# A change to a kernel

A Trainium2 kernel in raw Bass. Each change is traced through the code before it is run; then its result is given, and at the end why.

## The inputs

From the reference program:

~~~python
kernel_name = 'mk_seq_postln_d1_jaxref_r8_1c47c1'
_drawn_inputs = setup_inputs
def setup_inputs(seed: int=0):
    np.random.seed(seed)
    _w = jnp.asarray
    def _L0_attn_setup():
        import jax, jax.numpy as jnp
        import numpy as np
        NUM_HEADS = 16
        WINDOW_SIZE = 32
        key = jax.random.key(seed)
        ks = jax.random.split(key, 5)
        B, S, H = (2, 256, 128)
        scale = 0.02
        return {'x': jax.random.normal(ks[0], (B, S, H), dtype=jnp.float32), 'Wq': jax.random.normal(ks[1], (H, H), dtype=jnp.float32) * scale, 'bq': jnp.zeros((H,), dtype=jnp.float32), 'Wk': jax.random.normal(ks[2], (H, H), dtype=jnp.float32) * scale, 'bk': jnp.zeros((H,), dtype=jnp.float32), 'Wv': jax.random.normal(ks[3], (H, H), dtype=jnp.float32) * scale, 'bv': jnp.zeros((H,), dtype=jnp.float32), 'Wo': jax.random.normal(ks[4], (H, H), dtype=jnp.float32) * scale, 'bo': jnp.zeros((H,), dtype=jnp.float32)}
    _L0_attn_in = _L0_attn_setup()
    def _L0_ffn_setup():
        import jax, jax.numpy as jnp
        import numpy as np
        D = 128
        H = 512
        E = 8
        TOPK = 2
        CAP_F = 1.25
        key = jax.random.key(seed)
        ks = jax.random.split(key, 6)
        sc = 0.02
        return {'x': jax.random.normal(ks[0], (4, 256, D), jnp.float32), 'Wg': jax.random.normal(ks[1], (D, E), jnp.float32) * sc, 'bg': jnp.zeros((E,), jnp.float32), 'W1': jax.random.normal(ks[2], (E, D, H), jnp.float32) * sc, 'W2': jax.random.normal(ks[3], (E, D, H), jnp.float32) * sc, 'W3': jax.random.normal(ks[4], (E, H, D), jnp.float32) * sc}
    _L0_ffn_in = _L0_ffn_setup()
    _d = {'L0_attn_x': _L0_attn_in['x'], 'L0_attn_Wq': _L0_attn_in['Wq'], 'L0_attn_bq': _L0_attn_in['bq'], 'L0_attn_Wk': _L0_attn_in['Wk'], 'L0_attn_bk': _L0_attn_in['bk'], 'L0_attn_Wv': _L0_attn_in['Wv'], 'L0_attn_bv': _L0_attn_in['bv'], 'L0_attn_Wo': _L0_attn_in['Wo'], 'L0_attn_bo': _L0_attn_in['bo'], 'L0_ffn_Wg': _L0_ffn_in['Wg'], 'L0_ffn_bg': _L0_ffn_in['bg'], 'L0_ffn_W1': _L0_ffn_in['W1'], 'L0_ffn_W2': _L0_ffn_in['W2'], 'L0_ffn_W3': _L0_ffn_in['W3']}
    _x0 = _d['L0_attn_x']
    _d['L0_attn_x'] = jax.random.normal(jax.random.fold_in(jax.random.key(seed), 1), (4, 512, 128), dtype=_x0.dtype)
    del _x0
    return _d
def setup_inputs(seed=0):
    import zlib
    import numpy as np
    out = dict(_drawn_inputs(seed))
    spreads = {'L0_attn_bq': (0.0, 0.8),
     'L0_attn_bk': (0.0, 0.8),
     'L0_attn_bv': (0.0, 0.379),
     'L0_attn_bo': (0.0, 0.1),
     'L0_ffn_bg': (0.0, 0.8)}
    factors = {'L0_attn_Wq': 8.0,
     'L0_attn_Wk': 8.0,
     'L0_attn_Wv': 6.36,
     'L0_ffn_Wg': 8.0,
     'L0_ffn_W1': 8.0,
     'L0_ffn_W2': 8.0,
     'L0_ffn_W3': 8.0}
    for name, (base, spread) in spreads.items():
        noise = np.random.default_rng([zlib.crc32(name.encode()), seed]).standard_normal(out[name].shape)
        drawn = base * np.exp(spread * noise) if base else spread * noise
        out[name] = jnp.asarray(drawn.astype(out[name].dtype))
    for name, factor in factors.items():
        out[name] = (out[name] * factor).astype(out[name].dtype)
    return out
~~~

## The kernel

This version passes the check below. Parts that the changes do not touch are left out, as marked.

~~~python
from contextlib import ExitStack
import numpy as np
import concourse.bass as bass
from concourse import mybir
ALU = mybir.AluOpType
ACT = mybir.ActivationFunctionType
AX = mybir.AxisListType.X
F32 = mybir.dt.float32
F32R = mybir.dt.float32r
FP16 = mybir.dt.float16
BF16 = mybir.dt.bfloat16
I32 = mybir.dt.int32
P = 128
B, S, D = 4, 512, 128
T = B * S
NT = T // P
NH, HD = 16, 8
HG, NG = 4, 4
HALF = 16
QB, KW = 32, 64
UB = 8
UT = UB * QB
NU = T // UT
PAIRS = [(0, 2), (1, 3), (4, 6), (5, 7)]
SP = S + 2 * HALF
NTERM = 3
KR = NTERM * HG * HD
OC = 2 * HG * HD + 2
E, H, CAP = 8, 512, 320
HC = H // P
# ... lines 31 to 37 stand in the diff
SCALE = float(HD) ** -0.5
EPS = 1e-5
def constants():
# ... lines 41 to 50 left out
    half = np.zeros((P, 4 * P + QB + (S // QB) * KW), np.uint16)
# ... lines 52 to 58 left out
    for half in range(2):
        for i, pair in enumerate(PAIRS):
# ... lines 61 to 82 left out
def layer_kernel(nc, x, w_proj, b_rows, W1, W2, W3, c_half, c_aux, c_f32, c_disp, out):
    x_d = x.rearrange("b (t p) d -> b p t d", p=P)
    out_d = out.rearrange("b (t p) d -> b p t d", p=P)
    disp = nc.dram_tensor("dispatched", [E * CAP + 2 * T, ROW], F32).ap()
# ... lines 87 to 97 stand in the diff
            return ctx.enter_context(nc.semaphore(name))
        def sb(name, shape, dt, c=ctx):
            return c.enter_context(nc.sbuf_tensor(name, shape, dt))
        def ps(name, dt=F32):
            return ctx.enter_context(nc.psum_tensor(name, [P, 512], dt))
        w_hi = sb("w_hi", [P, E, 3 * H], F32R)
# ... lines 104 to 110 stand in the diff
        mv = sb("mv", [P, 4, 2], F32)
        vareps = sb("vareps", [P, 4], F32)
        rstd = sb("rstd", [P, 4], F32)
        mhalf = sb("mhalf", [P, 4], F32)
        shift = sb("shift", [P, 4], F32)
        actx = ExitStack()
        x_sb = sb("x_sb", [P, NT, D], F32, actx)
        xT_hi = sb("xT_hi", [P, 2, SP], FP16, actx)
        xT_lo = sb("xT_lo", [P, 2, SP], FP16, actx)
        wp_hi = sb("wp_hi", [P, 4, D], FP16, actx)
        wp_lo = sb("wp_lo", [P, 4, D], FP16, actx)
# ... lines 122 to 124 left out
        wg, bias = w_proj_sb[:, 4 * D:4 * D + E], w_proj_sb[:, 4 * D + E:4 * D + E + 3]
# ... lines 126 to 130 left out
        p32 = sb("p32", [P, 2, 512], F32, actx)
        p_hi = sb("p_hi", [P, 2, 512], FP16, actx)
        p_lo = sb("p_lo", [P, 2, 512], FP16, actx)
        o32 = sb("o32", [P, 2, NG * 64], F32, actx)
        o_hi = sb("o_hi", [P, 4, 2, P], FP16, actx)
        o_lo = sb("o_lo", [P, 4, 2, P], FP16, actx)
        rden = sb("rden", [P, NG, 2], F32, actx)
        rmask = sb("rmask", [P, NG, 2, HG], F32, actx)
        nmax = sb("nmax", [P, 2, UB * NG], F32, actx)
        nmax2 = sb("nmax2", [P, 2, UB * NG], BF16, actx)
        mT = sb("mT", [96, 2, P], BF16, actx)
        at_hi = sb("at_hi", [P, UT], FP16, actx)
        at_lo = sb("at_lo", [P, UT], FP16, actx)
        res = sb("res", [P, 2, D], F32, actx)
        x2T = sb("x2T", [P, S], F32, actx)
        half = sb("half", [P, 4 * P + QB + (S // QB) * KW], BF16, actx)
        identb, tri, onehot = half[:, 0:P], half[:, P:2 * P], half[0:QB, 2 * P:3 * P]
        merge = half[:, 3 * P:3 * P + QB].bitcast(FP16)
        mask = half[0:QB, 3 * P + QB:3 * P + QB + (S // QB) * KW].rearrange("j (b k) -> j b k", k=KW)
        aux = sb("aux", [96, 2, 4, NG, P], BF16, actx)
        ones = sb("ones", [P, P], BF16, actx)
# ... lines 152 to 157 left out
        label = sb("label", [P, TR, E], BF16, actx)
        seq = sb("seq", [P, TR, E], F32, actx)
        base = sb("base", [P, E], F32, actx)
        slot = sb("slot", [P, 2, TR], F32, actx)
        flat = sb("flat", [P, 2, TR], F32, actx)
        valid = sb("valid", [P, 2, TR], F32, actx)
# ... lines 164 to 170 stand in the diff
        xe = sb("xe", [P, 4, 3, ROW], F32, ectx)
        xeT_hi = sb("xeT_hi", [P, 2, CAP], F32R, ectx)
# ... lines 173 to 184 left out
        s_bank = [ps("s_bank0"), ps("s_bank1")]
        t_bank = [ps("t_bank0"), ps("t_bank1")]
        o_bank = [ps("o_bank0"), ps("o_bank1")]
        m_bank = [ps("m_bank0"), ps("m_bank1")]
        def mb(use):
            return m_bank[spare[use] % 2]
        def count(*use):
            return spare[use] + 1
        x_in = [sem(f"x_in{b}") for b in range(B)]
        wp_in, consts_in, aux_in, rows_in = map(sem, ("wp_in", "consts_in", "aux_in", "rows_in"))
        mT_rows, ret_rows = sem("mT_rows"), sem("ret_rows")
        zeroed, dram_set = sem("zeroed"), sem("dram_set")
        wp_split_hi, wp_split = sem("wp_split_hi"), sem("wp_split")
        spare_filled, spare_free = sem("spare_filled"), sem("spare_free")
# ... lines 199 to 202 left out
        qx_ve, qx_act, qx_gp = sem("qx_ve"), sem("qx_act"), sem("qx_gp")
        vx_hi_done = sem("vx_hi_done")
        s_filled, s_maxed = sem("s_filled"), sem("s_maxed")
        nmax_hi, nmax_split = sem("nmax_hi"), sem("nmax_split")
        t_filled, p32_done, p_hi_done, p_lo_done = map(sem, ("t_filled", "p32_done", "p_hi_done", "p_lo_done"))
        o_filled, o32_done, o_hi_done, o_lo_done = map(sem, ("o_filled", "o32_done", "o_hi_done", "o_lo_done"))
        at_hi_done = sem("at_hi_done")
        bo_added = sem("bo_added")
        var_done, rstd_done, x2_done, x2b_done = map(sem, ("var_done", "rstd_done", "x2_done", "x2b_done"))
        gap_done, egap_done, label_done = map(sem, ("gap_done", "egap_done", "label_done"))
        slot_done, index_done, rows_done, x2a_rows = map(sem, ("slot_done", "index_done", "rows_done", "x2a_rows"))
        sent = [sem(f"sent{i}") for i in range(len(GROUPS))]
        w_in = [sem(f"w_in{i}") for i in range(3)]
        w_hi_done, w_split = sem("w_hi_done"), sem("w_split")
# ... lines 217 to 226 left out
        def expand_wait(engine, u, half):
            engine.wait_ge(q3_in, 16 * NTERM * (u // 2 + 1))
            if u >= 2:
                engine.wait_ge(t_filled, 4 * (u - 2) + 2 * half + 2)
        def expand_aps(u, half, h):
            first = (u % 2) * UB + 4 * half
            src = q3[:, :, first * QB:(first + 4) * QB].rearrange("p g (b q) -> p g b q", q=QB)
            return src, qx[:, u % 2, :, 4 * half:4 * half + 4, h * QB:(h + 1) * QB]
# ... lines 235 to 238 left out
        def _(sp):
# ... lines 240 to 263 left out
            def w_load(n):
                e, part = divmod(n, 3)
                if n >= 3:
                    sp.wait_ge(w_split, n - 2)
                dst, src = w_raw[:, n % 3, :], (W1, W2, W3)[part][e]
                if part == 2:
                    dst, src = dst.rearrange("p (c d) -> p c d", c=HC), src.rearrange("(c p) d -> p c d", p=P)
                sp.dma_start(dst, src).then_inc(w_in[part], 16)
# ... lines 272 to 275 left out
            sp.dma_start(aux[:].rearrange("p a b c d -> p (a b c d)"), c_aux.bitcast(BF16)).then_inc(aux_in, 16)
            sp.dma_start(rows[:], b_rows.partition_broadcast(P)).then_inc(rows_in, 16)
            sp.dma_start(disp[0:E * CAP, :], c_disp).then_inc(dram_set, 16)
# ... lines 279 to 289 stand in the diff
                    parts_read(b, 0)
            for e in range(E):
                if e == 0:
                    for i, (_, n) in enumerate(GROUPS):
                        sp.wait_ge(sent[i], 16 * 2 * n)
# ... lines 295 to 308 left out
        def _(gp):
# ... lines 310 to 330 left out
            def w_split_third(n):
                e, part = divmod(n, 3)
                gp.wait_ge(w_in[part], 16 * (e + 1))
                cols = slice(part * H, (part + 1) * H)
                gp.wait_ge(w_hi_done, n + 1)
                gp.tensor_tensor(w_lo[:, e, cols], w_raw[:, n % 3, :], w_hi[:, e, cols].bitcast(F32),
                                 ALU.subtract).then_inc(w_split, 1)
            def o_low(n):
                j = n % 4
                gp.wait_ge(o_hi_done, n + 1)
                gp.tensor_tensor(o_lo[:, j].rearrange("p s (g c) -> p s g c", g=NG),
                                 o32[:, n % 2, :].rearrange("p (g s c) -> p s g c", g=NG, s=2),
                                 o_hi[:, j].rearrange("p s (g c) -> p s g c", g=NG),
                                 ALU.subtract).then_inc(o_lo_done, 1)
            steps = [1]
            def link(ins):
                steps[0] += 1
# ... lines 348 to 360 stand in the diff
                link(gp.tensor_scalar(f, pos[:, :, 0:n], -float(CAP), float(E * CAP), ALU.mult, ALU.add))
                link(gp.tensor_tensor(f, f, sl, ALU.add))
                link(gp.tensor_tensor(f, f, table(SM_FLAT), ALU.subtract))
# ... lines 364 to 371 stand in the diff
                gp.wait_ge(index_done, i + 1)
                gp.wait_ge(rows_done, i + 1)
# ... lines 374 to 384 stand in the diff
                gp.tensor_tensor(xb, xb, rows[:, 0:D].unsqueeze(1).to_broadcast([P, TR, D]), ALU.add).then_inc(bo_added, 1)
            expand(0, 0)
# ... lines 387 to 412 stand in the diff
                for j in range(3):
                    n = P if j < 2 else 64
                    gp.indirect_dma_start(
                        back, bass.IndirectOffsetOnAxis(ap=ret[0:n, e % 4, j:j + 1], axis=0),
                        ye[0:n, e % 2, j, :], None).then_inc(returned[e % 2], 16)
            for b in range(B + 1):
                if b < B:
                    gp.wait_ge(y_in[b], 32)
                    gp.tensor_tensor(y01[:, b, 0], y01[:, b, 0], y01[:, b, 1], ALU.add).then_inc(y_sum, 1)
# ... lines 422 to 429 left out
        def _(act):
            def o_high(n):
                act.wait_ge(o32_done, n + 1)
                if n % 4 == 0 and n >= 4:
                    act.wait_ge(spare_filled, count("AT", n // 4 - 1))
                act.activation(o_hi[:, n % 4].rearrange("p s (g c) -> p s g c", g=NG),
                               o32[:, n % 2, :].rearrange("p (g s c) -> p s g c", g=NG, s=2), ACT.Copy).then_inc(o_hi_done, 1)
            def prepare(what, i):
# ... lines 438 to 440 left out
                if what in "qk":
# ... lines 442 to 445 left out
                    act.activation(qk_hi[:, c, :], mb((what, i))[:, :], ACT.Identity,
                                   bias=bias[:, c:c + 1]).then_inc(qk_hi_done, 1)
                if what == "V":
                    act.wait_ge(spare_filled, count(what, i))
                    v = mb((what, i))[:, :].rearrange("p (a c) -> p a c", c=32)
                    act.activation(vx_hi[0:64, i % 2, :, 0:32], v[0:64], ACT.Copy).then_inc(vx_hi_done, 1)
                    act.activation(vx_hi[64:128, i % 2, :, 32:64], v[64:128], ACT.Copy).then_inc(vx_hi_done, 1)
            def expand(u, half):
                expand_wait(act, u, half)
                src, dst = expand_aps(u, half, 2)
                act.activation(dst, src, ACT.Copy, scale=small[0:KR, SM_ROW + 2:SM_ROW + 3]).then_inc(qx_act, 1)
            act.wait_ge(wp_in, 16)
            act.activation(wp_hi[:].rearrange("p a b -> p (a b)"), w_proj_sb[:, 0:4 * D], ACT.Copy).then_inc(wp_split_hi, 1)
            act.wait_ge(consts_in, 32)
            act.wait_ge(zeroed, 19)
            for what in ("xT", "q", "k"):
# ... lines 462 to 507 stand in the diff
            def expert_out(e):
                act.wait_ge(w3_done, HC * (e + 1))
                if e >= 2:
                    act.wait_ge(yb_filled, e - 1)
                act.activation(yT[:, e % 2, :], o_bank[e % 2][:, 0:CAP], ACT.Copy).then_inc(yT_done, 1)
# ... lines 513 to 537 left out
        def _(ve):
            steps = [0]
            def link(ins):
                steps[0] += 1
                ins.then_inc(chain, 1)
                ve.wait_ge(chain, steps[0])
# ... lines 544 to 564 left out
            def expand(u, half):
                expand_wait(ve, u, half)
                for h in range(2):
                    src, dst = expand_aps(u, half, h)
                    ve.tensor_scalar(dst, src, small[0:KR, SM_ROW + h:SM_ROW + h + 1], None, ALU.mult).then_inc(qx_ve, 1)
            def low_p(n):
                ve.wait_ge(p_hi_done, n + 1)
                if n >= 2:
                    ve.wait_ge(o_filled, n - 1)
                ve.tensor_tensor(p_lo[:, n % 2, :], p32[:, n % 2, :], p_hi[:, n % 2, :],
                                 ALU.subtract).then_inc(p_lo_done, 1)
            def normalise_first(n):
                ve.wait_ge(o_filled, n + 1)
                o = o_bank[n % 2][:, 0:NG * OC].rearrange("p (g c) -> p g c", g=NG)
                steps[0] += 1
                ve.reciprocal(rden[:], o[:, :, 64:66]).then_inc(chain, 1)
            def normalise(n):
                ve.wait_ge(chain, steps[0])
                o = o_bank[n % 2][:, 0:NG * OC].rearrange("p (g c) -> p g c", g=NG)
                link(ve.tensor_tensor(rmask[:], rden[:].unsqueeze(3).to_broadcast([P, NG, 2, HG]),
                                      small[:, SM_HEAD:SM_HEAD + HG].unsqueeze(1).unsqueeze(1).to_broadcast([P, NG, 2, HG]),
                                      ALU.mult))
                if n >= 2:
                    ve.wait_ge(o_lo_done, n - 1)
                ve.tensor_tensor(o32[:, n % 2, :].rearrange("p (g a c) -> p g a c", g=NG, a=8),
                                 o[:, :, 0:64].rearrange("p g (a c) -> p g a c", a=8),
                                 rmask[:].rearrange("p g s h -> p g (s h)").unsqueeze(3).to_broadcast([P, NG, 8, HD]),
                                 ALU.mult).then_inc(o32_done, 1)
            def route(i):
# ... lines 594 to 600 left out
                ve.tensor_tensor(g, mb(("LG", i))[:, 0:n * E].rearrange("p (t e) -> p t e", e=E),
                                 rows[:, D:D + E].unsqueeze(1).to_broadcast([P, n, E]), ALU.add).then_inc(spare_free, 1)
                ve.wait_ge(spare_free, count("LG", i))
                rev = small[:, SM_REV:SM_REV + E].unsqueeze(1).to_broadcast([P, n, E])
                for k in range(2):
# ... lines 606 to 610 left out
                    if k == 0:
                        link(ve.scalar_tensor_tensor(out=g, in0=pick[:, 0, 0:n], scalar=-3.0e38, in1=g,
                                                     op0=ALU.mult, op1=ALU.add))
                ve.tensor_tensor(label[:, 0:n], pick[:, 0, 0:n], pick[:, 1, 0:n], ALU.add).then_inc(label_done, 1)
# ... lines 615 to 621 stand in the diff
                link(ve.tensor_tensor(seq[:, 0:n], m[:, 0:n * E].rearrange("p (t e) -> p t e", e=E),
                                      base[:].unsqueeze(1).to_broadcast([P, n, E]), ALU.add))
                ve.tensor_tensor(base[:], m[:, TR * E:TR * E + E], base[:], ALU.add).then_inc(spare_free, 1)
# ... lines 625 to 631 left out
                ve.wait_ge(egap_done, i + 1)
                if i == 0:
                    ve.wait_ge(x2a_rows, 1)
                ve.wait_ge(x2b_done, i + 1)
                link(ve.tensor_scalar(wgt[:, 0, 0:n], egap[:, 0:n], 1.0, None, ALU.add))
                xa, xb = x2a[:, first:first + n, D], x2b[:, off:off + n, D]
                link(ve.reciprocal(xa, wgt[:, 0, 0:n]))
                ve.tensor_tensor(xb, xa, egap[:, 0:n], ALU.mult).then_inc(rows_done, 1)
            for what in ("xT", "q", "k"):
# ... lines 641 to 706 stand in the diff
                                 ALU.subtract).then_inc(xeT_split, 1)
                if e >= 4:
                    ve.wait_ge(returned[e % 2], 48 * ((e - 4) // 2 + 1))
                ve.wait_ge(xe_in[e % 4], 32 * (e // 4 + 1))
                ve.tensor_copy(ret[:, e % 4, 0:2], xe[:, e % 4, 0:2, D + 1]).then_inc(ret_done, 1)
                ve.tensor_copy(ret[0:64, e % 4, 2:3], xe[0:64, e % 4, 2, D + 1:D + 2]).then_inc(ret_done, 1)
# ... lines 713 to 750 left out
        def _(pe):
            def spare_bank(use):
                if spare[use] >= 2:
                    pe.wait_ge(spare_free, spare[use] - 1)
                return mb(use)
# ... lines 756 to 793 left out
            def output(n):
                u, j = divmod(n, 4)
                pe.wait_ge(p_lo_done, n + 1)
                if j == 0:
                    pe.wait_ge(spare_free, count("V", u))
                if n >= 2:
                    pe.wait_ge(o32_done, n - 1)
                for g in range(NG):
                    o = o_bank[n % 2][:, g * OC:(g + 1) * OC]
                    hi, lo = p_hi[:, n % 2, g * P:(g + 1) * P], p_lo[:, n % 2, g * P:(g + 1) * P]
                    pe.matmul(o, hi, vx_hi[:, u % 2, j * NG + g, :], start=True, stop=False)
                    pe.matmul(o, hi, vx_lo[:, u % 2, j * NG + g, :], start=False, stop=False)
                    mm = pe.matmul(o, lo, vx_hi[:, u % 2, j * NG + g, :], start=False, stop=True)
                mm.then_inc(o_filled, 1)
            def prepare(what, i):
# ... lines 809 to 813 left out
                if what in "qk":
# ... lines 815 to 821 left out
                    mm = pe.matmul(m[:, :], wp_lo[:, c, :], xh, start=False, stop=True)
                if what == "V":
                    for k, (first, _) in enumerate(PAIRS):
# ... lines 825 to 829 left out
                        mm = pe.matmul(o, xl, wp_hi[:, 2, :], start=False, stop=True)
                mm.then_inc(spare_filled, 1)
            pe.wait_ge(consts_in, 32)
# ... lines 833 to 895 stand in the diff
                    pe.wait_ge(spare_free, len(spare))
                if e >= 1:
                    pe.wait_ge(xeT_split, e)
                for j in range(3):
                    n = P if j < 2 else 64
                    mm = pe.transpose(m_bank[0][:, j * P:j * P + n], xe[0:n, e % 4, j, 0:D], f32c[0:n, 0:n])
                mm.then_inc(xeT_filled, 1)
            def up(m):
# ... lines 904 to 911 stand in the diff
                for bank, first in ((s_bank[m % 2], 0), (t_bank[m % 2], H)):
                    cols = slice(first + c * P, first + (c + 1) * P)
                    pe.matmul(bank[:, 0:CAP], w_hi[:, e, cols], xh, start=True, stop=False)
                    pe.matmul(bank[:, 0:CAP], w_hi[:, e, cols], xl, start=False, stop=False)
                    mm = pe.matmul(bank[:, 0:CAP], w_lo[:, e, cols], xh, start=False, stop=True)
                mm.then_inc(ab_filled, 1)
            def down(m):
# ... lines 919 to 922 left out
                cols = slice(2 * H + c * P, 2 * H + (c + 1) * P)
# ... lines 924 to 928 left out
            def expert_back(e):
# ... lines 930 to 932 left out
                for j in range(3):
                    n = P if j < 2 else 64
                    mm = pe.transpose(m_bank[1][0:n, j * D:(j + 1) * D], yT[:, e % 2, j * P:j * P + n], ident)
                mm.then_inc(yb_filled, 1)
            expert_in(0)
            for m in range(HC * E + LAG + 1):
# ... lines 939 to 941 left out
                    expert_in(m // HC + 1)
                if LAG <= m < HC * E + LAG:
# ... lines 944 to 972 stand in the diff
    from concourse.bass_utils import run_bass_kernel_spmd
    nc = bacc.Bacc("TRN2", target_bir_lowering=False, num_devices=1)
    biases = [np.asarray(v).reshape(D, 1) for v in (L0_attn_bq, L0_attn_bk, L0_attn_bv)]
# ... lines 976 to 991 left out
~~~

## The check

Each version is built for the chip and then run in the instruction-level simulator with its race detector on. The run must end, and the outputs must be finite and agree with the reference within bounds. A version can fail by a data race, a semaphore race, a deadlock, NaN or inf, wrong values, a read of memory that it has not written, or a refusal by the build. The simulator fills memory that was never written with NaN and refuses most reads of bytes that still belong to an earlier tile. The race detector takes semaphore waits and drains, with what follows from them, as order. Queue order serves between TensorE's matmuls and transposes, except in the row-tile case below; on another engine it does not order a compute instruction's write after an earlier compute instruction's read, whatever the distance. It also counts as data races, when nothing orders them, two engines on one PSUM bank and 32-partition quadrant, reads included; two matmuls from different row tiles of one tiling mode into one bank and quadrant; and two Pool instructions in which different Q7 cores both read or both write the same 16 partitions, the cores being counted from each operand's start partition. A wait on an engine's compute instruction covers its earlier compute instructions. Most reads of SBUF or PSUM bytes last written under another tensor's name are refused, padding included.

## Change 1, to the kernel above

~~~diff
--- before.py
+++ after.py
@@ -31,7 +31,10 @@
 ROW = D + 2
 TR = S // P
 GROUPS = [(0, 4), (4, 4), (8, 4), (12, 2), (14, 2)]
-ROUNDS = NU + 3
+SPU = 4
+LAG_K, LAG_O, LAG_H = 4, 5, 6
+STEPS = SPU * (NU + 3)
+RING = 8
 SM_HEAD, SM_ROW, SM_REV, SM_TOK, SM_DUMP, SM_FLAT, SM = 0, 4, 8, 16, 32, 64, 96
 LAG = 3
 BIG = -1.0e30
@@ -87,11 +90,8 @@
     back = nc.dram_tensor("returned", [2 * T + E * CAP, D], F32).ap()
     parts = nc.dram_tensor("qk_parts", [B, 2, 2, P, S], FP16).ap()
     order = [("xT", 0), ("q", 0), ("k", 0)]
-    for u in range(ROUNDS):
-        for j in range(4):
-            order += [use for use in after_step(u, j) if use[0] in PSUM_USES]
-        if u < NU:
-            order += [("mT", u)]
+    for s in range(STEPS):
+        order += [use for use in after_step(s) if use[0] in PSUM_USES]
     spare = {use: n for n, use in enumerate(order)}
     with ExitStack() as ctx:
         def sem(name):
@@ -104,7 +104,7 @@
         w_lo = sb("w_lo", [P, E, 3 * H], F32R)
         w_raw = sb("w_raw", [P, 3, H], F32)
         x2a = sb("x2a", [P, NT, ROW], F32)
-        x2b = sb("x2b", [P, TR, ROW], F32)
+        x2b = sb("x2b", [P, RING, ROW], F32)
         f32c = sb("f32c", [P, P + SM], F32)
         ident, small = f32c[:, 0:P], f32c[:, P:P + SM]
         stats = sb("stats", [P, 4, 6], F32)
@@ -164,7 +164,7 @@
         gap = sb("gap", [P, TR], F32, actx)
         egap = sb("egap", [P, TR], F32, actx)
         wgt = sb("wgt", [P, 2, TR], F32, actx)
-        index = sb("index", [P, 2, TR], I32, actx)
+        index = sb("index", [P, 2, RING], I32, actx)
         zero = sb("zero", [P, D], F32, actx)
         actx.close()
         ectx = ExitStack()
@@ -279,11 +279,10 @@
             sp.wait_ge(zeroed, 1)
             sp.dma_start(back[0:2 * T, :].rearrange("(p r) d -> p r d", p=P),
                          zero[:].unsqueeze(1).to_broadcast([P, 2 * T // P, D])).then_inc(dram_set, 16)
-            for u in range(NU):
-                for i in range(3):
-                    w_load(3 * u + i)
-                b = u // 2 + 1
-                if u % 2 == 0 and b < B:
+            for n in range(3 * E):
+                w_load(n)
+                if n % 4 == 2 and n // 4 + 1 < B:
+                    b = n // 4 + 1
                     parts_write(b, 0)
                     parts_write(b, 1)
                     parts_read(b, 1)
@@ -348,13 +347,12 @@
                 ins.then_inc(gp_chain, 1)
                 gp.wait_ge(gp_chain, steps[0])
             def expand(u, half):
-                if u < NU:
-                    expand_wait(gp, u, half)
-                    src, dst = expand_aps(u, half, 3)
-                    gp.tensor_scalar(dst, src, small[0:KR, SM_ROW + 3:SM_ROW + 4], 1.0, ALU.mult, ALU.mult).then_inc(qx_gp, 1)
-            def send(i):
+                expand_wait(gp, u, half)
+                src, dst = expand_aps(u, half, 3)
+                gp.tensor_scalar(dst, src, small[0:KR, SM_ROW + 3:SM_ROW + 4], 1.0, ALU.mult, ALU.mult).then_inc(qx_gp, 1)
+            def send_indices(i):
                 first, n = GROUPS[i]
-                off = first % TR
+                off = first % RING
                 f, v, sl, ix = flat[:, :, 0:n], valid[:, :, 0:n], slot[:, :, 0:n], index[:, :, off:off + n]
                 table = lambda at: small[:, at:at + 2 * NT].rearrange("p (k t) -> p k t", k=2)[:, :, first:first + n]
                 gp.wait_ge(slot_done, i + 1)
@@ -364,8 +362,8 @@
                 link(gp.tensor_scalar(v, sl, float(CAP), 1.0, ALU.is_le, ALU.mult))
                 link(gp.tensor_tensor(f, f, v, ALU.mult))
                 link(gp.tensor_tensor(f, f, table(SM_DUMP), ALU.add))
-                if i >= 1 and off == 0:
-                    gp.wait_ge(sent[i - 1], 16 * 2 * GROUPS[i - 1][1])
+                if first >= RING:
+                    gp.wait_ge(sent[first // TR - 2], 16 * 2 * TR)
                 link(gp.tensor_copy(ix, f))
                 gp.tensor_scalar(x2b[:, off:off + n, D + 1], small[:, SM_TOK + first:SM_TOK + first + n], float(T), 1.0,
                                  ALU.add, ALU.mult).then_inc(index_done, 1)
@@ -374,11 +372,12 @@
                 gp.wait_ge(x2b_done, i + 1)
                 if i == 0:
                     gp.wait_ge(dram_set, 32)
-                for t in range(n):
-                    for k in range(2):
-                        gp.indirect_dma_start(
-                            disp, bass.IndirectOffsetOnAxis(ap=index[:, k, off + t:off + t + 1], axis=0),
-                            x2a[:, first + t, :] if k == 0 else x2b[:, off + t, :], None).then_inc(sent[i], 16)
+            def send(i, t, k):
+                first = GROUPS[i][0]
+                off = first % RING + t
+                gp.indirect_dma_start(
+                    disp, bass.IndirectOffsetOnAxis(ap=index[:, k, off:off + 1], axis=0),
+                    x2a[:, first + t, :] if k == 0 else x2b[:, off, :], None).then_inc(sent[i], 16)
             def add_bias(b):
                 gp.wait_ge(spare_filled, count("xT", b))
                 xb = x_sb[:, b * TR:(b + 1) * TR, :]
@@ -387,26 +386,27 @@
             expand(0, 1)
             gp.wait_ge(rows_in, 16)
             add_bias(0)
-            for u in range(ROUNDS):
-                for j in range(4):
-                    if 1 <= u <= NU and j < 3:
-                        w_split_third(3 * (u - 1) + j)
-                    if 1 <= u <= NU and j >= 1:
-                        o_low(4 * (u - 1) + j - 1)
-                    if j == 2 and u + 1 < NU:
-                        expand(u + 1, 0)
-                    for what, i in after_step(u, j):
-                        if what == "WO":
-                            gp.wait_ge(var_done, i + 1)
-                            gp.tensor_tensor(rstd[:, 0:2], vareps[:, 0:2], mhalf[:, 0:2], ALU.pow).then_inc(rstd_done, 1)
-                        if what == "q":
-                            add_bias(i)
-                        if what == "RK":
-                            send(i)
-                if 1 <= u <= NU:
-                    o_low(4 * (u - 1) + 3)
-                if u + 1 < NU:
-                    expand(u + 1, 1)
+            to_send = []
+            for s in range(STEPS):
+                if 0 <= s - LAG_H < SPU * NU:
+                    o_low(s - LAG_H)
+                for what, i in after_step(s - 1):
+                    if what == "WO":
+                        gp.wait_ge(var_done, i + 1)
+                        gp.tensor_tensor(rstd[:, 0:2], vareps[:, 0:2], mhalf[:, 0:2], ALU.pow).then_inc(rstd_done, 1)
+                    if what == "q":
+                        add_bias(i)
+                    if what == "RK":
+                        send_indices(i)
+                        to_send += [(i, t, k) for t in range(GROUPS[i][1]) for k in range(2)]
+                if split_in(s) is not None:
+                    w_split_third(split_in(s))
+                if s < SPU * (NU - 1) and s % SPU >= 2:
+                    expand(s // SPU + 1, s % SPU - 2)
+                now = 1 if s < SPU * (NU + 1) else 2 if s < STEPS - 5 else len(to_send)
+                for tile in to_send[:now]:
+                    send(*tile)
+                to_send = to_send[now:]
             for e in range(E):
                 gp.wait_ge(ye_done, 3 * (e + 1))
                 gp.wait_ge(ret_done, 2 * (e + 1))
@@ -462,46 +462,42 @@
                 prepare(what, 0)
             expand(0, 0)
             expand(0, 1)
-            for u in range(ROUNDS):
-                for j in range(4):
-                    if 1 <= u <= NU:
-                        n = 4 * (u - 1) + j
-                        act.wait_ge(t_filled, n + 1)
-                        if n >= 2:
-                            act.wait_ge(p_lo_done, n - 1)
-                            act.wait_ge(o_filled, n - 1)
-                        act.activation(p32[:, n % 2, :], t_bank[n % 2][:, :], ACT.Exp, scale=SCALE).then_inc(p32_done, 1)
-                        act.activation(p_hi[:, n % 2, :], t_bank[n % 2][:, :], ACT.Exp, scale=SCALE).then_inc(p_hi_done, 1)
-                        if j >= 1:
-                            o_high(n - 1)
-                        if j < 3:
-                            w = 3 * (u - 1) + j
-                            act.wait_ge(w_in[w % 3], 16 * (w // 3 + 1))
-                            act.activation(w_hi[:, w // 3, (w % 3) * H:(w % 3 + 1) * H], w_raw[:, w % 3, :],
-                                           ACT.Copy).then_inc(w_hi_done, 1)
-                    if j == 2 and u + 1 < NU:
-                        expand(u + 1, 0)
-                    for what, i in after_step(u, j):
-                        if what in ("xT", "q", "k", "V"):
-                            prepare(what, i)
-                        if what == "AT":
-                            act.wait_ge(spare_filled, count(what, i))
-                            act.activation(at_hi[:], mb((what, i))[:, 0:UT], ACT.Identity, bias=bias[:, 2:3]).then_inc(at_hi_done, 1)
-                        if what == "copy":
-                            first, n = GROUPS[i]
-                            off = first % TR
-                            act.wait_ge(x2_done, first + n)
-                            if i >= 1 and off == 0:
-                                act.wait_ge(sent[i - 1], 16 * 2 * GROUPS[i - 1][1])
-                            act.activation(x2b[:, off:off + n, 0:D], x2a[:, first:first + n, 0:D], ACT.Copy).then_inc(x2b_done, 1)
-                        if what == "LG":
-                            act.wait_ge(gap_done, i + 1)
-                            n = GROUPS[i][1]
-                            act.activation(egap[:, 0:n], gap[:, 0:n], ACT.Exp).then_inc(egap_done, 1)
-                if 1 <= u <= NU:
-                    o_high(4 * (u - 1) + 3)
-                if u + 1 < NU:
-                    expand(u + 1, 1)
+            for s in range(STEPS):
+                if 0 <= s - LAG_H < SPU * NU:
+                    o_high(s - LAG_H)
+                for what, i in after_step(s - 1):
+                    if what in ("xT", "q", "k", "V"):
+                        prepare(what, i)
+                    if what == "AT":
+                        act.wait_ge(spare_filled, count(what, i))
+                        act.activation(at_hi[:], mb((what, i))[:, 0:UT], ACT.Identity, bias=bias[:, 2:3]).then_inc(at_hi_done, 1)
+                    if what == "XT2":
+                        first, n = GROUPS[i]
+                        off = first % RING
+                        act.wait_ge(x2_done, first + n)
+                        if first >= RING:
+                            act.wait_ge(sent[first // TR - 2], 16 * 2 * TR)
+                        act.activation(x2b[:, off:off + n, 0:D], x2a[:, first:first + n, 0:D], ACT.Copy).then_inc(x2b_done, 1)
+                n = s - LAG_K
+                if 0 <= n < SPU * NU:
+                    act.wait_ge(t_filled, n + 1)
+                    if n >= 2:
+                        act.wait_ge(p_lo_done, n - 1)
+                        act.wait_ge(o_filled, n - 1)
+                    act.activation(p32[:, n % 2, :], t_bank[n % 2][:, :], ACT.Exp, scale=SCALE).then_inc(p32_done, 1)
+                    act.activation(p_hi[:, n % 2, :], t_bank[n % 2][:, :], ACT.Exp, scale=SCALE).then_inc(p_hi_done, 1)
+                if split_in(s) is not None:
+                    w = split_in(s)
+                    act.wait_ge(w_in[w % 3], 16 * (w // 3 + 1))
+                    act.activation(w_hi[:, w // 3, (w % 3) * H:(w % 3 + 1) * H], w_raw[:, w % 3, :],
+                                   ACT.Copy).then_inc(w_hi_done, 1)
+                if s < SPU * (NU - 1) and s % SPU >= 2:
+                    expand(s // SPU + 1, s % SPU - 2)
+                for what, i in after_step(s - 1):
+                    if what == "LG":
+                        act.wait_ge(gap_done, i + 1)
+                        n = GROUPS[i][1]
+                        act.activation(egap[:, 0:n], gap[:, 0:n], ACT.Exp).then_inc(egap_done, 1)
             def expert_in(e):
                 act.wait_ge(xeT_filled, e + 1)
                 act.activation(xeT_hi[:, e % 2, :], m_bank[0][:, 0:CAP], ACT.Copy).then_inc(xeT_hi_done, 1)
@@ -615,7 +611,7 @@
                 ve.tensor_tensor(gap[:, 0:n], top[:, 1, 0:n], top[:, 0, 0:n], ALU.subtract).then_inc(gap_done, 1)
             def place(i):
                 first, n = GROUPS[i]
-                off = first % TR
+                off = first % RING
                 w = tmp[:, 0:n]
                 ve.wait_ge(spare_filled, count("RK", i))
                 m = mb(("RK", i))
@@ -641,66 +637,60 @@
                 prepare(what, 0)
             expand(0, 0)
             expand(0, 1)
-            for u in range(ROUNDS):
-                for j in range(4):
-                    if u < NU:
-                        n = 4 * u + j
-                        ve.wait_ge(s_filled, n + 1)
-                        ve.tensor_reduce(nmax[:, u % 2, 8 * j:8 * j + 8], s_bank[n % 2][:, :].rearrange("p (a k) -> p a k", k=KW),
-                                         AX, ALU.max, negate=True).then_inc(s_maxed, 1)
-                    if 1 <= u <= NU:
-                        if j >= 1:
-                            normalise_first(4 * (u - 1) + j - 1)
-                        low_p(4 * (u - 1) + j)
-                        if j >= 1:
-                            normalise(4 * (u - 1) + j - 1)
-                    if j == 2 and u + 1 < NU:
-                        expand(u + 1, 0)
-                    for what, i in after_step(u, j):
-                        if what in ("xT", "q", "k", "V"):
-                            prepare(what, i)
-                        if what == "AT":
-                            ve.wait_ge(at_hi_done, i + 1)
-                            ve.scalar_tensor_tensor(out=at_lo[:], in0=mb((what, i))[:, 0:UT], scalar=bias[:, 2:3],
-                                                    in1=at_hi[:], op0=ALU.add, op1=ALU.subtract).then_inc(spare_free, 1)
-                        if what == "WO":
-                            ve.wait_ge(spare_filled, count(what, i))
-                            ve.wait_ge(bo_added, i // 2 + 1)
-                            ve.tensor_tensor(res[:], mb((what, i))[:, 0:UT].rearrange("p (t d) -> p t d", t=2),
-                                             x_sb[:, 2 * i:2 * i + 2, :], ALU.add).then_inc(spare_free, 1)
-                            ve.wait_ge(spare_free, count(what, i))
-                            for t in range(2):
-                                link(ve.bn_stats(stats[:, t, :], res[:, t, :]))
-                            for t in range(2):
-                                link(ve.bn_aggr(mv[:, t, :], stats[:, t, :]))
-                            ve.tensor_scalar(vareps[:, 0:2], mv[:, 0:2, 1], EPS, None, ALU.add).then_inc(var_done, 1)
-                        if what == "XT2":
-                            ve.wait_ge(spare_filled, count(what, i))
-                            cols = GROUPS[i][1] * P
-                            ve.tensor_copy(x2T[:, 0:cols], mb((what, i))[:, 0:cols]).then_inc(spare_free, 1)
-                        if what == "LG":
-                            route(i)
-                        if what == "RK":
-                            place(i)
-                        if what == "norm":
-                            ve.wait_ge(rstd_done, i + 1)
-                            for t in range(2):
-                                ve.tensor_scalar(x2a[:, 2 * i + t, 0:D], res[:, t, :], mv[:, t, 0:1], rstd[:, t:t + 1],
-                                                 ALU.subtract, ALU.mult).then_inc(x2_done, 1)
-                            ve.wait_ge(x2_done, 2 * i + 2)
+            for s in range(STEPS):
+                u, j = divmod(s, SPU)
                 if u < NU:
-                    ve.wait_ge(s_maxed, 4 * u + 4)
-                    ve.tensor_copy(nmax2[:, 0, :], nmax[:, u % 2, :]).then_inc(nmax_hi, 1)
-                    ve.wait_ge(nmax_hi, u + 1)
-                    ve.tensor_tensor(nmax2[:, 1, :], nmax[:, u % 2, :], nmax2[:, 0, :], ALU.subtract).then_inc(nmax_split, 1)
-                if 1 <= u <= NU:
-                    normalise_first(4 * (u - 1) + 3)
-                    normalise(4 * (u - 1) + 3)
-                if u + 1 < NU:
-                    expand(u + 1, 1)
-                if u < NU:
-                    ve.wait_ge(spare_filled, count("mT", u))
-                    ve.tensor_copy(mT[0:64, u % 2, :], mb(("mT", u))[0:64, 0:64].bitcast(BF16)).then_inc(spare_free, 1)
+                    ve.wait_ge(s_filled, s + 1)
+                    ve.tensor_reduce(nmax[:, u % 2, 8 * j:8 * j + 8], s_bank[s % 2][:, :].rearrange("p (a k) -> p a k", k=KW),
+                                     AX, ALU.max, negate=True).then_inc(s_maxed, 1)
+                    if j == SPU - 1:
+                        ve.wait_ge(s_maxed, s + 1)
+                        ve.tensor_copy(nmax2[:, 0, :], nmax[:, u % 2, :]).then_inc(nmax_hi, 1)
+                        ve.wait_ge(nmax_hi, u + 1)
+                        ve.tensor_tensor(nmax2[:, 1, :], nmax[:, u % 2, :], nmax2[:, 0, :], ALU.subtract).then_inc(nmax_split, 1)
+                for what, i in after_step(s - 1):
+                    if what in ("xT", "q", "k", "V"):
+                        prepare(what, i)
+                    if what == "mT":
+                        ve.wait_ge(spare_filled, count(what, i))
+                        ve.tensor_copy(mT[0:64, i % 2, :], mb((what, i))[0:64, 0:64].bitcast(BF16)).then_inc(spare_free, 1)
+                    if what == "AT":
+                        ve.wait_ge(at_hi_done, i + 1)
+                        ve.scalar_tensor_tensor(out=at_lo[:], in0=mb((what, i))[:, 0:UT], scalar=bias[:, 2:3],
+                                                in1=at_hi[:], op0=ALU.add, op1=ALU.subtract).then_inc(spare_free, 1)
+                    if what == "WO":
+                        ve.wait_ge(spare_filled, count(what, i))
+                        ve.wait_ge(bo_added, i // 2 + 1)
+                        ve.tensor_tensor(res[:], mb((what, i))[:, 0:UT].rearrange("p (t d) -> p t d", t=2),
+                                         x_sb[:, 2 * i:2 * i + 2, :], ALU.add).then_inc(spare_free, 1)
+                        ve.wait_ge(spare_free, count(what, i))
+                        for t in range(2):
+                            link(ve.bn_stats(stats[:, t, :], res[:, t, :]))
+                        for t in range(2):
+                            link(ve.bn_aggr(mv[:, t, :], stats[:, t, :]))
+                        ve.tensor_scalar(vareps[:, 0:2], mv[:, 0:2, 1], EPS, None, ALU.add).then_inc(var_done, 1)
+                    if what == "norm":
+                        ve.wait_ge(rstd_done, i + 1)
+                        for t in range(2):
+                            ve.tensor_scalar(x2a[:, 2 * i + t, 0:D], res[:, t, :], mv[:, t, 0:1], rstd[:, t:t + 1],
+                                             ALU.subtract, ALU.mult).then_inc(x2_done, 1)
+                    if what == "XT2":
+                        ve.wait_ge(spare_filled, count(what, i))
+                        cols = GROUPS[i][1] * P
+                        ve.tensor_copy(x2T[:, 0:cols], mb((what, i))[:, 0:cols]).then_inc(spare_free, 1)
+                if 0 <= s - LAG_O < SPU * NU:
+                    normalise_first(s - LAG_O)
+                if 0 <= s - LAG_K < SPU * NU:
+                    low_p(s - LAG_K)
+                if 0 <= s - LAG_O < SPU * NU:
+                    normalise(s - LAG_O)
+                if s < SPU * (NU - 1) and j >= 2:
+                    expand(u + 1, j - 2)
+                for what, i in after_step(s - 1):
+                    if what == "LG":
+                        route(i)
+                    if what == "RK":
+                        place(i)
             def expert_in(e):
                 ve.wait_ge(xeT_hi_done, e + 1)
                 ve.tensor_tensor(xeT_lo[:, e % 2, :], m_bank[0][:, 0:CAP], xeT_hi[:, e % 2, :].bitcast(F32),
@@ -833,63 +823,59 @@
             pe.wait_ge(zeroed, 19)
             for what in ("xT", "q", "k"):
                 prepare(what, 0)
-            for u in range(ROUNDS):
-                for j in range(4):
-                    if u < NU:
-                        scores_q(4 * u + j)
-                    if 1 <= u <= NU:
-                        if u == 1 and j == 0:
-                            pe.wait_ge(aux_in, 16)
-                            pe.wait_ge(mT_rows, 2)
-                        scores_k(4 * (u - 1) + j)
-                        if j >= 1:
-                            output(4 * (u - 1) + j - 1)
-                    for what, i in after_step(u, j):
-                        if what not in PSUM_USES:
-                            continue
-                        if what in ("xT", "q", "k", "V"):
-                            prepare(what, i)
-                            continue
-                        m = spare_bank((what, i))
-                        first, n = GROUPS[i] if what in ("XT2", "LG", "RK") else (0, 0)
-                        if what == "AT":
-                            pe.wait_ge(o_lo_done, 4 * i + 4)
-                            for k, pair in enumerate(PAIRS):
-                                for s, blk in enumerate(pair):
-                                    o = m[:, blk * QB:(blk + 1) * QB]
-                                    pe.matmul(o, o_hi[:, k, s, :], merge, start=True, stop=False)
-                                    mm = pe.matmul(o, o_lo[:, k, s, :], merge, start=False, stop=True)
-                        if what == "WO":
-                            pe.wait_ge(spare_free, count("AT", i))
-                            for t in range(2):
-                                o, ah, al = m[:, t * D:(t + 1) * D], at_hi[:, t * P:(t + 1) * P], at_lo[:, t * P:(t + 1) * P]
-                                pe.matmul(o, ah, wp_hi[:, 3, :], start=True, stop=False)
-                                pe.matmul(o, ah, wp_lo[:, 3, :], start=False, stop=False)
-                                mm = pe.matmul(o, al, wp_hi[:, 3, :], start=False, stop=True)
-                        if what == "XT2":
-                            pe.wait_ge(x2_done, first + n)
-                            for t in range(n):
-                                mm = pe.transpose(m[:, t * P:(t + 1) * P], x2a[:, first + t, 0:D], ident)
-                        if what == "LG":
-                            pe.wait_ge(spare_free, count("XT2", i))
-                            for t in range(n):
-                                mm = pe.matmul(m[:, t * E:(t + 1) * E], x2T[:, t * P:(t + 1) * P], wg, start=True, stop=True)
-                        if what == "RK":
-                            pe.wait_ge(label_done, i + 1)
-                            for t in range(n):
-                                o = m[:, t * E:(t + 1) * E]
-                                for s in range(t + 1):
-                                    pe.matmul(o, tri if s == t else ones[:], label[:, s, :], start=(s == 0), stop=(s == t))
-                            for t in range(n):
-                                mm = pe.matmul(m[:, TR * E:(TR + 1) * E], ones[:], label[:, t, :], start=(t == 0), stop=(t == n - 1))
-                        mm.then_inc(spare_filled, 1)
-                if 1 <= u <= NU:
-                    output(4 * (u - 1) + 3)
-                if u < NU:
-                    m = spare_bank(("mT", u))
-                    pe.wait_ge(nmax_split, u + 1)
-                    pe.transpose(m[0:64, 0:64].bitcast(BF16), nmax2[:].rearrange("p s c -> p (s c)"),
-                                 identb).then_inc(spare_filled, 1)
+            for s in range(STEPS):
+                if s < SPU * NU:
+                    scores_q(s)
+                if 0 <= s - LAG_K < SPU * NU:
+                    if s == LAG_K:
+                        pe.wait_ge(aux_in, 16)
+                        pe.wait_ge(mT_rows, 2)
+                    scores_k(s - LAG_K)
+                if 0 <= s - LAG_O < SPU * NU:
+                    output(s - LAG_O)
+                for what, i in after_step(s):
+                    if what not in PSUM_USES:
+                        continue
+                    if what in ("xT", "q", "k", "V"):
+                        prepare(what, i)
+                        continue
+                    m = spare_bank((what, i))
+                    first, n = GROUPS[i] if what in ("XT2", "LG", "RK") else (0, 0)
+                    if what == "mT":
+                        pe.wait_ge(nmax_split, i + 1)
+                        mm = pe.transpose(m[0:64, 0:64].bitcast(BF16), nmax2[:].rearrange("p s c -> p (s c)"), identb)
+                    if what == "AT":
+                        pe.wait_ge(o_lo_done, 4 * i + 4)
+                        for k, pair in enumerate(PAIRS):
+                            for half_, blk in enumerate(pair):
+                                o = m[:, blk * QB:(blk + 1) * QB]
+                                pe.matmul(o, o_hi[:, k, half_, :], merge, start=True, stop=False)
+                                mm = pe.matmul(o, o_lo[:, k, half_, :], merge, start=False, stop=True)
+                    if what == "WO":
+                        pe.wait_ge(spare_free, count("AT", i))
+                        for t in range(2):
+                            o, ah, al = m[:, t * D:(t + 1) * D], at_hi[:, t * P:(t + 1) * P], at_lo[:, t * P:(t + 1) * P]
+                            pe.matmul(o, ah, wp_hi[:, 3, :], start=True, stop=False)
+                            pe.matmul(o, ah, wp_lo[:, 3, :], start=False, stop=False)
+                            mm = pe.matmul(o, al, wp_hi[:, 3, :], start=False, stop=True)
+                    if what == "XT2":
+                        pe.wait_ge(x2_done, first + n)
+                        for t in range(n):
+                            mm = pe.transpose(m[:, t * P:(t + 1) * P], x2a[:, first + t, 0:D], ident)
+                    if what == "LG":
+                        pe.wait_ge(spare_free, count("XT2", i))
+                        for t in range(n):
+                            mm = pe.matmul(m[:, t * E:(t + 1) * E], x2T[:, t * P:(t + 1) * P], wg, start=True, stop=True)
+                    if what == "RK":
+                        pe.wait_ge(label_done, i + 1)
+                        for t in range(n):
+                            o = m[:, t * E:(t + 1) * E]
+                            for before in range(t + 1):
+                                pe.matmul(o, tri if before == t else ones[:], label[:, before, :],
+                                          start=(before == 0), stop=(before == t))
+                        for t in range(n):
+                            mm = pe.matmul(m[:, TR * E:(TR + 1) * E], ones[:], label[:, t, :], start=(t == 0), stop=(t == n - 1))
+                    mm.then_inc(spare_filled, 1)
             def expert_in(e):
                 pe.wait_ge(xe_in[e % 4], 32 * (e // 4 + 1))
                 if e == 0:
@@ -904,8 +890,7 @@
                 e, c = divmod(m, HC)
                 if c == 0:
                     pe.wait_ge(xeT_split, e + 1)
-                if m == 0:
-                    pe.wait_ge(w_split, 3 * E)
+                    pe.wait_ge(w_split, 3 * (e + 1))
                 if m >= 2:
                     pe.wait_ge(h_done, m - 1)
                 xh, xl = xeT_hi[:, e % 2, :], xeT_lo[:, e % 2, :]
@@ -944,29 +929,31 @@
                     down(m - LAG)
                 if m % HC == (HC + LAG) % HC and m >= HC + LAG:
                     expert_back((m - HC - LAG) // HC)
-PSUM_USES = ("xT", "q", "k", "V", "AT", "WO", "XT2", "LG", "RK")
-def after_step(u, j):
+PSUM_USES = ("xT", "q", "k", "V", "mT", "AT", "WO", "XT2", "LG", "RK")
+def after_step(s):
+    u, j = divmod(s, SPU)
     uses = []
-    if 0 <= u - 2 < NU:
-        if j == 1:
-            uses.append(("AT", u - 2))
-        if j == 2:
-            uses.append(("WO", u - 2))
+    if s < 0:
+        return uses
+    if u < NU and j == SPU - 1:
+        uses.append(("mT", u))
+    if 0 <= u - 2 < NU and j >= 1:
+        uses.append(("", "AT", "WO", "norm")[j:j + 1] + (u - 2,))
     if u < NU and j == 0:
         uses.append(("V", u))
     if u < NU and u % 2 == 0 and u // 2 + 1 < B and j >= 1:
         uses.append(("", "xT", "q", "k")[j:j + 1] + (u // 2 + 1,))
     for i, (first, n) in enumerate(GROUPS):
         if first + n == 2 * (u - 3) + 2:
-            if j == 2:
-                uses.append(("LG", i))
-            if j == 3:
+            if j < 2:
+                uses.append((("XT2", "LG")[j], i))
+            if j == (SPU - 1 if u < NU else 2):
                 uses.append(("RK", i))
-    if 0 <= u - 3 < NU and j == 0:
-        uses.append(("norm", u - 3))
-        uses += [(what, i) for i, (first, n) in enumerate(GROUPS) if first + n == 2 * (u - 3) + 2
-                 for what in ("copy", "XT2")]
     return uses
+def split_in(s):
+    if s >= SPU * (NU + 1):
+        return 2 * NU + s - SPU * (NU + 1)
+    return (s - SPU) // 2 if s > SPU and s % 2 else None
 def kernel(L0_attn_x, L0_attn_Wq, L0_attn_bq, L0_attn_Wk, L0_attn_bk, L0_attn_Wv, L0_attn_bv, L0_attn_Wo, L0_attn_bo,
            L0_ffn_Wg, L0_ffn_bg, L0_ffn_W1, L0_ffn_W2, L0_ffn_W3):
     import concourse.bacc as bacc
~~~

### Trace

1. Hunks in order.
 - Constants: `STEPS = SPU * (NU + 3)` = 44 (NU = 2048/256 = 8), lags 4, 5, 6, `RING = 8`.
 - `order`: flat over `after_step(s)`, with mT now inside it. It fixes the `spare` numbers and hence the `m_bank` parity and the `spare_filled`/`spare_free` counts.
 - `x2b` and `index`: 4 slots become 8.
 - SP: `w_load(n)` runs for n = 0..23, with parts traffic at n = 2, 6, 10.
 - Pool: `send` is split into `send_indices` and single sends queued in `to_send`. The ring wait becomes `sent[first // TR - 2]`.
 - Pool, ACT and VE loops: one step s each. Most use `after_step(s - 1)`, while PE uses `after_step(s)`.
 - VE `place`: `off` modulo RING.
 - `up`: `w_split` wait per expert.
 - `after_step` rewritten, `split_in` added.

2. Ring of 8. The groups start at 0, 4, 8, 12, 14, so `off` is 0, 4, 0, 4, 6. Could a slot be rewritten before its DMA has read it? For first = 8 the wait is `sent[0]`; for 12 and 14 it is `sent[1]`, each at 16·2·4 = 128. Groups 0 and 1 have 4 tiles × 2 sends × 16 = 128, the full total, and the Trainium skill says only the full count means that the data landed. ACT (D columns) and Pool (index, column D+1) wait directly. VE's column D follows `ve.wait_ge(x2b_done, i + 1)`. This closes. Growth is 4·130·4 + 2·4·4 = 2112 bytes per partition; several allocations are left out, so no total can be formed.

3. Are all sends issued? `RK` for groups 0 to 4 stands at s = 19, 27, 34, 38, 42, and Pool takes each one step later. Group 0 goes one per step in 20..27, group 1 in 28..35. Group 2 is queued at 35 behind group 1's last send, sends six in 36..38, and the rest go at 39 where `now = len(to_send)`. Group 4 goes at 43, the last step. All issued.

4. Weight thirds. `split_in`: s = 5 gives 0, s = 7 gives 1, s = 35 gives 15, s = 36 gives 16, s = 43 gives 23. Each third appears once and in order. `w_load(n)` waits for `w_split` n − 2: third 19 at s = 39 needs third 16, split at s = 36. `up` waits for `3 * (e + 1)`, which covers expert e's three thirds. Closed.

5. Attention lags.
 - Step s runs `scores_k(s-4)` and `output(s-5)` on PE, `low_p(s-4)` and `normalise(s-5)` on VE.
 - `output(n)` needs `p_lo_done` n+1, from VE step n+4; it runs at PE step n+5.
 - `o_low(n-2)`, needed by `normalise(n)` at VE step n+5, is at Pool step n+4.
 - `AT(i)` at s = 4i+9 needs `o_lo_done` 4i+4, from Pool's first action in step 4i+9 after ACT's first action there.
 - V(u) is in PE step 4u after `output(4u-5)`, the last reader of that vx half.
 These close.

6. Spare banks. `spare_bank` waits `pe.wait_ge(spare_free, spare[use] - 1)`: when use number N is filled, N − 1 frees must have arrived, so every earlier use but the newest must be freed. Frees now come a step later, since VE reads `after_step(s - 1)`. And for u < NU VE's step s opens with `ve.wait_ge(s_filled, s + 1)`, which PE's `scores_q(s)` supplies at the start of PE step s. So for u < NU a use filled in PE step s − 1 cannot be freed until PE has left step s − 1. Can one step hold three PSUM uses? The third would need the first freed.

7. Lists by hand.
 - s = 0: V(0). s = 1: xT(1). s = 3: mT(0), k(1).
 - s = 9 (u = 2, j = 1): AT(0), xT(2). Two uses: xT(2) needs only what precedes AT(0) to be freed, so it goes through.
 - s = 11: mT(2), k(2). Two.
 - s = 16 (u = 4, j = 0): V(4), and group 0 since 4 = 2·(4−3)+2, so XT2(0). Two.
 - s = 17 (u = 4, j = 1): AT(2) from `0 <= u - 2 < NU`; xT(3) since 4 is even and 4//2+1 = 3 < 4; LG(0). Three: AT(2), xT(3), LG(0), in that order.

8. PE step 17. Let AT(2) be number N. PE runs `scores_q(17)`, `scores_k(13)`, `output(12)`, then AT(2), which needs N − 1 frees. Those include V(4)'s, freed by VE in step 17. Then xT(3) as N + 1 needs N frees, through XT2(0), also from VE step 17, where `after_step(16)` is handled. VE step 17 needs `s_filled` 18, which `scores_q(17)` has given. Both fill. LG(0) is N + 2 and `m = spare_bank((what, i))` waits for `spare_free >= N + 1`, so AT(2) must be freed.

9. VE frees AT(2) with the `scalar_tensor_tensor` into `at_lo`, in VE step 18 under `after_step(17)`. Before it stands, for u = 4 < NU, `ve.wait_ge(s_filled, 19)`. The nineteenth fill is `scores_q(18)`, in PE step 18, behind LG(0) in PE's instruction stream. PE waits for VE's free, VE waits for PE's next scores: a cycle.

10. Could another free fill the count? VE's prepare body is left out, so the engine freeing xT(3) is not printed directly. On ACT, the printed parts of `prepare` increment `qk_hi_done` and `vx_hi_done`, never `spare_free`. VE calls `prepare` for xT after AT in the same step 18 list, hence behind the same `s_filled` wait. The count convention `count(use)` = `spare[use] + 1`, used in waits on `spare_free`, and the final `len(spare)`, mean one free per use in order, so no surplus is indicated. The body of `scores_q` is also left out, but VE's `s_filled, s + 1` together with the passing code's `n + 1` fixes one increment per call.

11. Why did the old schedule not stick? There WO, q and LG shared u = 4, j = 2, also three, but VE handled `after_step(u, j)` in the same step j as PE, with no wait for the next scores before the free. The new one-step delay removes that. A second instance stands at s = 19: mT(4), k(3), RK(0), where RK needs mT(4) freed in VE step 20 behind `s_filled` 21; it is never reached.

12. Ranking. No race or wrong value was found ahead of step 17; the ring, sends and weight thirds hold. The cycle of steps 8 and 9 does not depend on timing: PE stands at LG(0)'s bank wait and VE at the wait for `scores_q(18)`, after which ACT and Pool stop too. The forecast is a deadlock.

Verdict before the run: it deadlocks (chance of passing: 4 in 100).

### Result

The version deadlocked.

~~~text
DeadlockException: Deadlock detected!
simulate(): machine quiescent with 12 timeline(s) still parked — deadlock:
  Core 0: PE waits for DVE, DVE waits for PE.
  Core 0: PE is stuck at I-3545 (EventSemaphore, just before kernel.py:868): spare_free (Sem115) is 23 and must be >= 24. DVE I-1749 (TensorScalarPtr, kernel.py:659) would add 1, but comes 1 instruction after I-1747, where DVE is stuck; 35 more instructions would add to it.
  Core 0: DVE is stuck at I-1747 (TensorReduce, kernel.py:644): s_filled (Sem126) is 18 and must be >= 19. PE I-3562 (Matmult, kernel.py:762) would add 1, but comes 15 instructions after I-3545, where PE is stuck; 13 more instructions would add to it.
  Core 0: PL is stuck at I-334 (TensorTensor, kernel.py:340): o_hi_done (Sem136) is 13 and must be >= 14. ACT I-968 (Activation, kernel.py:435) would add 1, but comes 6 instructions after I-959, where ACT is st
~~~

## Trying a fix

Steps 8 and 9: PE at `LG(0)`, number 25, needs `spare_free` 24 and has 23. DVE's free of `AT(2)` stands behind `s_filled` 19, which has 18. Step 11 names s = 19 too. A repair needs at most two PSUM uses per step. The message is cut at ACT.

~~~diff
--- before.py
+++ after.py
@@ -945,9 +945,12 @@
         uses.append(("", "xT", "q", "k")[j:j + 1] + (u // 2 + 1,))
     for i, (first, n) in enumerate(GROUPS):
-        if first + n == 2 * (u - 3) + 2:
-            if j < 2:
-                uses.append((("XT2", "LG")[j], i))
-            if j == (SPU - 1 if u < NU else 2):
-                uses.append(("RK", i))
+        start = SPU * (first + n + 4) // 2
+        if start < 2 * SPU * (B - 1):
+            gaps = (0, SPU, SPU + 1)
+        elif start < SPU * NU:
+            gaps = (0, 1, SPU - 1)
+        else:
+            gaps = (0, 1, 2)
+        uses += [(what, i) for what, at in zip(("XT2", "LG", "RK"), gaps) if s == start + at]
     return uses
 def split_in(s):
~~~

Only `LG(0)` and `RK(0)` move, to s = 20 and 21, so no step holds three PSUM uses. The new risk is send timing: group 0 now goes in Pool steps 22 to 29, and group 1 ends in step 36, just before ACT step 37 waits for `sent[1]`. Pool step 37 would be too late, since `w_split_third(17)` needs ACT first. Hidden races, or waits in left-out lines, remain possible because the first run stopped early. Chance of passing: 80 in 100.

The patched version passed the check.

The pass confirms that, with `LG(0)` and `RK(0)` moved, the check meets no deadlock, race or wrong value; the patched version was not run on a chip. The patch cures the fault: it removes the third use of s = 17 and of s = 19 and adds no wait. It gives up early routing of group 0, whose sends start two Pool steps later. The words before the run, that a repair needs at most two PSUM uses per step, were too strict: a free of `AT(2)` placed before VE's `s_filled` wait would also break this cycle, though no such version was run. The step count for group 1's last send was recounted by hand, and no run tested a later one.

## Why change 1 failed

The rule that decides the case is the code's own, in `spare_bank`: `pe.wait_ge(spare_free, spare[use] - 1)`. A third use in one step therefore needs the first one freed. Before the change three uses also shared a step (WO, q and LG at u = 4, j = 2), but VE handled them in the same step as PE, with no wait for the next scores in front of the free.

A chip would hang too: the cycle is in the program's own waits, and the Trainium skill's hang page lists unsatisfiable semaphore waits as a cause.

The trace in hindsight. Steps 8 and 9 decided it, and they hold. Step 10 rested on the left-out VE prepare body and on `scores_q`; the counts in the message settle that no other engine supplies a surplus free and that the fills count as assumed. Step 6's general claim leaned on the same left-out frees. The second instance of step 11, RK(0) at s = 19, was not reached in the failing run; the patched version lacks it, since RK(0) moves to s = 21 beside AT(3) alone.

To carry over. When a software-pipelined schedule makes the consumer of a two-bank ring lag its producer by one step, list the ring uses of every step: a third use needs the first freed, and that free may stand behind the producer's next step.
